# A change to a kernel

A Trainium2 kernel in Tile. Each change is traced through the code before it is run; then its result is given, and at the end why.

## The inputs

From the reference program:

~~~python
kernel_name = 'mk_adaln_d2_jaxref_r8_c41b63'
~~~

The reference program's inputs, by name, type and shape:

~~~text
L0_attn_x: float32 [8, 512, 128]
L0_attn_Wq: float32 [128, 128]
L0_attn_bq: float32 [128]
L0_attn_Aq: float32 [8, 128]
L0_attn_Bq: float32 [128, 8]
L0_attn_Wk: float32 [128, 128]
L0_attn_bk: float32 [128]
L0_attn_Ak: float32 [8, 128]
L0_attn_Bk: float32 [128, 8]
L0_attn_Wv: float32 [128, 128]
L0_attn_bv: float32 [128]
L0_attn_Av: float32 [8, 128]
L0_attn_Bv: float32 [128, 8]
L0_attn_Wo: float32 [128, 128]
L0_attn_bo: float32 [128]
L0_attn_Ao: float32 [8, 128]
L0_attn_Bo: float32 [128, 8]
L0_ffn_w_router: float32 [8, 128]
L0_ffn_W1: float32 [8, 512, 128]
L0_ffn_b1: float32 [8, 512]
L0_ffn_W2: float32 [8, 128, 512]
L0_ffn_b2: float32 [8, 128]
L0_ffn_Ws1: float32 [512, 128]
L0_ffn_bs1: float32 [512]
L0_ffn_Ws2: float32 [128, 512]
L0_ffn_bs2: float32 [128]
L0_c: float32 [8, 128]
L0_wmod: float32 [128, 768]
L1_attn_conv_w: float32 [128, 1, 4]
L1_attn_conv_b: float32 [128]
L1_attn_Win: float32 [128, 80]
L1_attn_b_in: float32 [80]
L1_attn_Wout: float32 [16, 128]
L1_attn_b_out: float32 [128]
L1_attn_A_log: float32 [16]
L1_ffn_dw_kernel: float32 [128, 1, 3]
L1_ffn_dw_bias: float32 [128]
L1_ffn_pw_w: float32 [128, 128]
L1_ffn_pw_b: float32 [128]
L1_ffn_router_w: float32 [8, 128]
L1_ffn_router_b: float32 [8]
L1_ffn_expert_w: float32 [8, 128, 128]
L1_ffn_expert_b: float32 [8, 128]
L1_ffn_out_w: float32 [128, 128]
L1_ffn_out_b: float32 [128]
L1_ffn_norm_w: float32 [128]
L1_ffn_ff_down_w: float32 [32, 128]
L1_ffn_ff_down_b: float32 [32]
L1_ffn_ff_up_w: float32 [128, 32]
L1_ffn_ff_up_b: float32 [128]
L1_c: float32 [8, 128]
L1_wmod: float32 [128, 768]
~~~

## The kernel

This version passes the check below. Parts that the changes do not touch are left out, as marked.

~~~python
import math
from contextlib import ExitStack
import concourse.bass as bass
import concourse.tile as tile
from concourse import mybir
from concourse.masks import make_identity
from concourse._compat import with_exitstack
from concourse.bass import IndirectOffsetOnAxis
FP = mybir.dt.float32
I32 = mybir.dt.int32
U32 = mybir.dt.uint32
AF = mybir.ActivationFunctionType
ALU = mybir.AluOpType
AX = mybir.AxisListType
PSUM = bass.MemoryType.PSUM
B, S, D = 8, 512, 128
P = 128
NC4 = S // P
NT = B * NC4
NE, NF = 8, 4
# ... lines 21 to 25 left out
BLK = 256
PB = (6, 2)
PC = tuple(n * NC4 for n in PB)
CAP = tuple(n * S for n in PB)
NBLK = tuple(2 * n * S // BLK + NE - 1 for n in PB)
def home(b):
    return (0, b) if b < PB[0] else (1, b - PB[0])
# ... lines 33 to 44 left out
        self.engine, self.pin = engine, pin
# ... lines 46 to 69 left out
):
    nc = tc.nc
    V, A, G, T, Q = nc.vector, nc.scalar, nc.gpsimd, nc.tensor, nc.sync
    const = ctx.enter_context(tc.tile_pool(name="const", bufs=1))
    stat = ctx.enter_context(tc.tile_pool(name="stat", bufs=4))
# ... lines 75 to 77 left out
        return const.tile(shape, FP, tag=name, name=name)
# ... lines 79 to 81 left out
    for b in range(B):
        xb = ct([P, NC4, D], f"x{b}")
        nc.sync.dma_start(out=xb, in_=x_in[b].rearrange("(c p) d -> p c d", p=P))
        xs.append(xb)
    ident = ct([P, P], "ident")
# ... lines 87 to 117 left out
    def col(name, i=0, n=1):
        a = COLS[name][0] + i
        return pc[:, a : a + n]
# ... lines 121 to 124 left out
    tri = ct([P, NE, NE], "tri")
# ... lines 126 to 128 left out
    ones = ct([P, P], "ones")
    V.memset(ones, 1.0)
    before = ct([P, P], "before")
# ... lines 132 to 158 left out
    ga_rows = ct([P, B, D], "ga_rows")
# ... lines 160 to 162 left out
    with tc.tile_pool(name="ps0", bufs=3, space=PSUM) as ps0:
# ... lines 164 to 217 left out
    def modulate(dst, pt, mod, ks, kc, b):
        A.activation(
# ... lines 220 to 222 left out
            bias=mod[:, ks, b : b + 1],
            scale=mod[:, kc, b : b + 1],
# ... lines 225 to 240 left out
    def ranks(p, pool, on):
        shape = [P, NC4, NE, NE]
        pj = p.unsqueeze(2).to_broadcast(shape)
        pe = p.unsqueeze(3).to_broadcast(shape)
        gt = pool.tile(shape, FP, tag="rk_gt", name="rk_gt", bufs=1)
        eq = pool.tile(shape, FP, tag="rk_eq", name="rk_eq", bufs=1)
        V.tensor_tensor(gt, pj, pe, ALU.is_gt)
        V.tensor_tensor(eq, pj, pe, ALU.is_equal)
        G.tensor_tensor(eq, eq, tri.unsqueeze(1).to_broadcast(shape), ALU.mult)
        on.tensor_tensor(gt, gt, eq, ALU.add)
        rk = pool.tile([P, NC4, NE], FP, tag="rk", name="rk")
        if on is V:
            V.tensor_reduce(rk, gt, AX.X, ALU.add)
        else:
            folded(rk, gt)
        return rk
    def bc8(t):
        return t.unsqueeze(2).to_broadcast([P, NC4, NE])
    def root_begin(r, var, eps, scale=None, on=None):
# ... lines 260 to 273 left out
    dram = ctx.enter_context(tc.tile_pool(name="rows", bufs=1, space=bass.MemoryType.DRAM))
    x_rows = [dram.tile([NE * CAP[h], D], FP, tag=f"x_rows{h}", name=f"x_rows{h}") for h in range(2)]
    y_rows = [dram.tile([NBLK[h] * BLK, D], FP, tag=f"y_rows{h}", name=f"y_rows{h}") for h in range(2)]
    g_rows = [dram.tile([NE, S], FP, tag=f"g_rows{b}", name=f"g_rows{b}") for b in range(B)]
# ... lines 278 to 287 left out
    pin = tc.keep_in_program_order
    V, A, G, Q = (InOrder(e, pin) for e in (V, A, G, Q))
# ... lines 290 to 292 left out
    with tc.tile_pool(name="at", bufs=2) as at, tc.tile_pool(name="sc", bufs=4, space=PSUM) as psc, tc.tile_pool(
        name="mx", bufs=2, space=PSUM
    ) as pmx:
# ... lines 296 to 303 left out
        def pair(name):
            return pmx.tile([P, 2, S], FP, tag="mx", name=name)
        def bank(name):
            return psc.tile([P, NC4, P], FP, tag="sc", name=name)
        def flat(ps):
            return ps.rearrange("p c t -> p (c t)")
# ... lines 310 to 340 left out
        def values(b):
            ht = batch[b]["ht"]
            ps = bank("pv")
# ... lines 344 to 385 left out
        def scores(t, half):
# ... lines 387 to 389 left out
            for i in range(2):
                j = 2 * half + i
                r = 32 * j
                ps = flat(bank("ps"))
                pin(
                    T.matmul(
                        ps, lhsT=kt[r : r + 32, kc * P : (kc + 1) * P], rhs=qt[r : r + 32, :], start=True, stop=True
# ... lines 397 to 405 left out
        def weigh(g, qc):
            b, m = g // 4, g % 4
            q = slice(P * qc, P * qc + P)
            ps = bank("av")
# ... lines 410 to 436 left out
        def channels_back(b):
# ... lines 438 to 443 left out
            wo = at.tile([P, D], FP, tag="wo", name="wo")
# ... lines 445 to 456 left out
        after = {}
# ... lines 458 to 496 left out
        def tokens(b, step):
# ... lines 498 to 504 left out
            elif step <= NC4:
# ... lines 506 to 508 left out
                A.activation(
# ... lines 510 to 512 left out
                    bias=chosen["nm"][:, c : c + 1],
                    scale=rs2[:, b * NC4 + c : b * NC4 + c + 1],
# ... lines 515 to 528 left out
        def route(b):
            h, j = home(b)
            hh, i4 = half[h], slice(NC4 * j, NC4 * j + NC4)
# ... lines 532 to 539 left out
        def choose(b, step):
            h, j = home(b)
            hh, i4 = half[h], slice(NC4 * j, NC4 * j + NC4)
# ... lines 543 to 549 left out
            elif step == 2:
                sm = stat.tile([P, NC4], FP, tag="sm4", name="sm4")
                V.tensor_reduce(sm, pr, AX.X, ALU.add)
                V.reciprocal(sm, sm)
                G.tensor_tensor(pr, pr, bc8(sm), ALU.mult)
            elif step == 3:
                chosen["rk"] = ranks(pr, fr, G)
            else:
                rk = chosen.pop("rk")
                sel = chosen[b] = fr.tile([P, NC4, NE], FP, tag="sel", name="sel")
                V.tensor_scalar(sel, rk, 2.0, None, ALU.is_lt)
                which = hh["which"][:, :, i4, :]
                for k in range(2):
                    V.tensor_scalar(which[:, k, :, :], rk, float(k), None, ALU.is_equal)
                G.tensor_tensor(hh["gate"][:, i4, 0:NE], sel, pr, ALU.mult)
                tmp = fr.tile([P, 2, NC4, NE], FP, tag="tmp", name="tmp")
                G.tensor_tensor(tmp, which, pr.unsqueeze(1).to_broadcast([P, 2, NC4, NE]), ALU.mult)
                folded(hh["gates"][:, :, i4], tmp)
        def place(b, step):
            h, j = home(b)
            hh, i4 = half[h], slice(NC4 * j, NC4 * j + NC4)
            if step == 0:
                sel = chosen[b]
                ps = bank("pcount")
                counts = [ps[:, k, 0 : NC4 * NE] for k in range(2)]
                for m, dst in zip((before, ones), counts):
                    pin(T.matmul(dst, lhsT=m, rhs=sel.rearrange("p c e -> p (c e)"), start=True, stop=True))
                cnt = fr.tile([P, 2, NC4 * NE], FP, tag="cnt", name="cnt")
                A.copy(cnt, ps[:, 0:2, 0 : NC4 * NE])
                chosen["cnt"] = cnt
            elif step == 1:
                cnt = chosen.pop("cnt")
                ahead, tot = (cnt[:, k, :].rearrange("p (c e) -> p e c", e=NE) for k in range(2))
                nxt = hh["next"]
# ... lines 584 to 587 left out
            else:
                inc = chosen.pop("inc")
                tmp = fr.tile([P, 2, NC4, NE], FP, tag="tmp", name="tmp")
                at_e = inc.rearrange("p e c -> p c e").unsqueeze(1).to_broadcast([P, 2, NC4, NE])
                G.tensor_tensor(tmp, hh["which"][:, :, i4, :], at_e, ALU.mult)
                folded(hh["xrows"][:, :, i4], tmp)
                ux = chosen["ux", b] = fr.tile([P, 2, NC4], U32, tag="ux", name="ux")
                G.tensor_copy(ux, hh["xrows"][:, :, i4])
        def scatter(b, n):
            h, _ = home(b)
# ... lines 598 to 608 left out
        def table(h, step):
            hh, n, j = half[h], NBLK[h], CAP[h] // BLK
            shape = [P, n, NE]
            def tt(m, name):
                return fr.tile([P, NBLK[0] * NE], FP, tag=name, name=name, bufs=1)[:, 0:m]
            if step == 0:
                own = stat.tile([P, NE], FP, tag="own", name="own")
                V.scalar_tensor_tensor(own, count[:, 0:NE], -float(CAP[h]), hh["next"], ALU.mult, ALU.add)
                cmp = tt(NE * j, "cmp").rearrange("p (e j) -> p e j", j=j)
                steps = stat.tile([P, CAP[0] // BLK], FP, tag="steps", name="steps")[:, 0:j]
                V.tensor_scalar(steps, count[:, 0:j], float(BLK), None, ALU.mult)
                V.tensor_tensor(
                    cmp,
                    own.unsqueeze(2).to_broadcast([P, NE, j]),
                    steps.unsqueeze(1).to_broadcast([P, NE, j]),
                    ALU.is_gt,
                )
                ends = stat.tile([P, NE], FP, tag="ends", name="ends")
                V.tensor_reduce(ends, cmp, AX.X, ALU.add)
                cmp = tt(NE * NE, "cmp").rearrange("p (e j) -> p e j", j=NE)
                V.tensor_tensor(cmp, ends.unsqueeze(1).to_broadcast([P, NE, NE]), tri, ALU.mult)
                ahead = stat.tile([P, NE], FP, tag="ahead", name="ahead")
                V.tensor_reduce(ahead, cmp, AX.X, ALU.add)
                V.tensor_tensor(ends, ends, ahead, ALU.add)
                V.tensor_scalar(ahead, ahead, float(BLK), None, ALU.mult)
                V.scalar_tensor_tensor(hh["shift"], count[:, 0:NE], -float(CAP[h]), ahead, ALU.mult, ALU.add)
                blocks["ends"] = ends
            elif step == 1:
                cmb = blocks["cmb"] = tt(n * NE, "cmb").rearrange("p (n e) -> p n e", e=NE)
                V.tensor_tensor(
                    cmb,
                    count[:, 0:n].unsqueeze(2).to_broadcast(shape),
                    blocks.pop("ends").unsqueeze(1).to_broadcast(shape),
# ... lines 642 to 644 left out
                V.tensor_reduce(of, cmb, AX.X, ALU.add)
                V.tensor_scalar(of, of, float(NE - 1), None, ALU.min)
                V.tensor_copy(hh["of"], of)
                V.tensor_tensor(
                    cmb, of.unsqueeze(2).to_broadcast(shape), count[:, 0:NE].unsqueeze(1).to_broadcast(shape), ALU.is_equal
                )
            elif step == 2:
                wide = tt(n * NE, "wide").rearrange("p (n e) -> p n e", e=NE)
                V.tensor_tensor(wide, blocks["cmb"], hh["shift"].unsqueeze(1).to_broadcast(shape), ALU.mult)
                row0 = tt(n, "of")
                V.tensor_reduce(row0, wide, AX.X, ALU.add)
                V.scalar_tensor_tensor(row0, count[:, 0:n], float(BLK), row0, ALU.mult, ALU.subtract)
                V.tensor_scalar(row0, row0, float(NE * CAP[h] - BLK), None, ALU.min)
                V.tensor_copy(hh["row0"], row0)
            else:
                f = step - 3
                wide = tt(n * NE, "wide").rearrange("p (n e) -> p n e", e=NE)
                b1 = col("b1", 0, NE * NF).rearrange("p (e f) -> p f e", f=NF)
                G.tensor_tensor(wide, blocks["cmb"], b1[:, f : f + 1, :].to_broadcast(shape), ALU.mult)
                folded(hh["bias"][:, :, f], wide)
        def rows_back(h):
            hh = half[h]
            shape = [P, 2, PC[h], NE]
            tmp = fr.tile([P, 2 * PC[0] * NE], FP, tag="tmph", name="tmph", bufs=1)[:, 0 : 2 * PC[h] * NE]
            tmp = tmp.rearrange("p (k c e) -> p k c e", k=2, e=NE)
            V.tensor_tensor(
                tmp, hh["which"], hh["shift"].unsqueeze(1).unsqueeze(1).to_broadcast(shape), ALU.mult
            )
            yr = stat.tile([P, 2, PC[0]], FP, tag="yr", name="yr", bufs=1)[:, :, 0 : PC[h]]
            V.tensor_reduce(yr, tmp, AX.X, ALU.add)
            V.tensor_tensor(hh["yrows"], yr, hh["xrows"], ALU.add)
        def fill(h, i, n):
            wide = x_rows[h].rearrange("(p r) d -> p (r d)", p=P).rearrange("p (k s) -> p k s", s=P)
            Q.dma_start(out=wide[:, i : i + n, :], in_=zeros.unsqueeze(1).to_broadcast([P, n, P]))
        fills = [(h, i) for h in range(2) for i in range(0, NE * CAP[h] * D // P // P, 16)]
        for k, (h, i) in enumerate(fills):
            at_slot(2 * k, lambda h=h, i=i: fill(h, i, 16))
        steps = [(tokens, i) for i in range(NC4 + 2)] + [(turn,), (route,)]
        steps += [(choose, i) for i in range(5)] + [(place, i) for i in range(3)] + [(scatter, i) for i in range(2 * NC4)]
        when_slot = (51, 54, 55, 56, 57, 58, 62, 64, 66, 68, 70, 72, 76, 78, 80, 82)
        when_slot += tuple(84 + 2 * i for i in range(2 * NC4))
        for b in range(B - 1):
            for (do, *args), s in zip(steps, when_slot):
                at_slot(32 * b + s, lambda do=do, b=b, args=args: do(b, *args))
        for i in range(TABLE):
            at_slot(32 * PB[0] + 52 + (4 * i if i < 3 else 2 * i + 6), lambda i=i: table(0, i))
        def slot(s):
# ... lines 692 to 698 left out
            for do in after.get(s, []):
                do()
# ... lines 701 to 703 left out
        def when(t, do, *args):
            events.setdefault(t, []).append(lambda: do(*args))
        def lt(shape, name, tag=None, bufs=1):
            return lw.tile(shape, FP, tag=tag or name, name=name, bufs=bufs)
        def b4(b):
            return slice(NC4 * b, NC4 * b + NC4)
        shared, turned = {}, {}
        def routed(h, i):
            def fetch(it):
                e, r = (
                    nc.values_load(
# ... lines 715 to 718 left out
                        skip_runtime_bounds_check_because="held to the last one by a minimum",
                    )
                    for name, most in (("of", NE - 1), ("row0", NE * CAP[h] - BLK))
# ... lines 722 to 724 left out
                Q.dma_start(out=it["xg"], in_=x_rows[h][bass.ds(r, BLK), :].rearrange("(c p) d -> p c d", p=P))
                it["w1"] = fr.tile([P, NF * P], FP, tag="w1b", name="w1b", bufs=3)
                Q.dma_start(out=it["w1"], in_=w1t[:, bass.ds(e, 1), :].rearrange("p o f -> p (o f)"))
            def fetch_2(it):
                it["w2"] = fr.tile([P, NF, D], FP, tag="w2b", name="w2b", bufs=3)
                Q.dma_start(
# ... lines 731 to 733 left out
            def turn_in(it):
                ps = bank("pxt")
                for c in range(2):
                    pin(T.transpose(ps[:, c, :], it["xg"][:, c, :], ident))
                it["x"] = fw.tile([P, BLK], FP, tag="xt", name="xt")
                V.tensor_copy(it["x"], flat(ps)[:, 0:BLK])
            def leave(it, py):
                yb = fw.tile([P, 2, D], FP, tag="yb", name="yb", bufs=3)
                A.copy(yb, py[:, 0:2, :])
                Q.dma_start(
                    out=y_rows[h][BLK * i : BLK * (i + 1), :].rearrange("(c p) d -> p c d", p=P), in_=yb
                )
            return {
# ... lines 747 to 751 left out
                "bias": lambda f: half[h]["bias"][:, i, f : f + 1],
            }
        def everyone(b, i):
            h, j = home(b)
            hh = half[h]
            def fetch(it):
                if i == 0:
                    turned[b] = fw.tile([P, S], FP, tag="hl", name="hl", bufs=3)
                    Q.dma_start(out=turned[b], in_=h_chan[b])
                it["w1"], it["w2"] = ws1, ws2
                it["x"] = turned[b][:, BLK * i : BLK * (i + 1)]
            def turn_in(it):
                pg = bank("pgt")
                c0 = NC4 * j + 2 * i
                for c in range(2):
                    pin(T.transpose(pg[0 : NE + 1, c, :], hh["gate"][:, c0 + c, :], ident))
                it["gt"] = fw.tile([NE + 1, BLK], FP, tag="gt", name="gt", bufs=3)
                V.tensor_copy(it["gt"], flat(pg)[0 : NE + 1, 0:BLK])
            def first(it, py):
                for c in range(2):
                    pin(
                        T.matmul(
                            py[:, c, :],
                            lhsT=it["gt"][:, c * P : (c + 1) * P],
                            rhs=b2_sb,
                            start=(c == 0),
                            stop=False,
                            skip_group_check=True,
                        )
                    )
            def leave(it, py):
                if i == 0:
                    shared[b] = lt([P, NC4, D], "sh", bufs=B)
                A.copy(shared[b][:, 2 * i : 2 * i + 2, :], py[:, 0:2, :])
            it = {
                "fetch": fetch,
                "fetch_2": lambda it: None,
                "turn_in": turn_in,
                "leave": leave,
                "bias": lambda f: col("bs1", f),
                "shared": True,
            }
            it["first"] = lambda py: first(it, py)
            return it
        def up(it):
            ph = pair("ph").rearrange("p a (b t) -> p (a b) t", t=BLK)
            for f in range(NF):
                pin(T.matmul(ph[:, f, :], lhsT=it["w1"][:, f * P : (f + 1) * P], rhs=it["x"], start=True, stop=True))
            it["hid"] = fw.tile([P, NF, BLK], FP, tag="hid", name="hid")
            for f in range(NF):
                A.activation(it["hid"][:, f, :], ph[:, f, :], AF.Gelu_apprx_tanh, bias=it["bias"](f))
        def down(it):
            py = bank("pyb")
# ... lines 805 to 819 left out
        def gather(b, n):
            c, k = n // 2, n % 2
            h, j = home(b)
            if n == 0:
                gathered[b] = lt([P, 2, NC4, D], "yg", bufs=3)
# ... lines 825 to 832 left out
        def combine(b):
            h, j = home(b)
            acc, yg = shared[b], gathered.pop(b)
# ... lines 836 to 841 left out
            V.tensor_tensor(acc, acc, sb_rows[:, b : b + 1, :].to_broadcast([P, NC4, D]), ALU.mult)
            V.tensor_tensor(xs[b], xs[b], acc, ALU.add)
            stats(xs[b], mv3, b)
        k1 = {}
        def row_tiles(src, dst):
            for b0 in range(0, B, 4):
                pg = bank("prow")
                for b in range(b0, b0 + 4):
                    pin(
                        T.matmul(
                            pg[:, b - b0, :], lhsT=src[:, b : b + 1].to_broadcast([P, P]), rhs=ident, start=True, stop=True
                        )
                    )
                A.copy(dst[b0 // 4], pg)
        def fours(rows):
            return [rows[:, b0 : b0 + 4, :] for b0 in range(0, B, 4)]
        def scaled_rows(k, c, dst):
            g = stat.tile([P, B], FP, tag="mag", name="gcol")
            V.tensor_scalar(g, mod1[:, k, :], col(c), None, ALU.mult)
            row_tiles(g, fours(dst))
        def norm_row():
            pg = bank("pnw")
            pin(T.matmul(pg[:, 0, :], lhsT=col("norm_w").to_broadcast([P, P]), rhs=ident, start=True, stop=True))
            k1["nw"] = lt([P, D], "nw")
            A.copy(k1["nw"], pg[:, 0, :])
        def states_1():
            rep = lt([16, 8, 16], "rep")
            V.tensor_copy(rep, ident[0:16, 0:16].unsqueeze(1).to_broadcast([16, 8, 16]))
            pr = flat(bank("prep"))
            pin(
                T.matmul(
                    pr[:, 0 : 6 + D], lhsT=rep.rearrange("n b m -> n (b m)"), rhs=ssm_sb, start=True, stop=True
                )
            )
            sr = k1["sr"] = lt([P, 6 + D], "sr")
            V.tensor_copy(sr, pr[:, 0 : 6 + D])
            hm = lt([P, 2], "hm")
            V.tensor_reduce(hm, ident.rearrange("p (s h n) -> p h s n", h=2, n=16), AX.XY, ALU.add)
# ... lines 880 to 889 stand in the diff
                c = slice(16 * h, 16 * h + 16)
                V.tensor_copy(wip[:, 0, h, c], win_sb[:, 0:16])
                for k in (1, 2):
                    two = win_sb[:, 32 * k - 16 : 32 * k + 16].rearrange("p (n two) -> p n two", two=2)
# ... lines 894 to 900 stand in the diff
            small = k1["small"] = lt([P, 1], "small")
            V.tensor_scalar(small, an, -A_EPS, None, ALU.is_gt)
            large = lt([P, 1], "large")
            V.tensor_scalar(large, small, -1.0, 1.0, ALU.mult, ALU.add)
            asm = k1["asm"] = lt([P, 1], "asm")
            V.tensor_mul(asm, an, small)
            inva = k1["inva"] = lt([P, 1], "inva")
# ... lines 908 to 925 stand in the diff
                V.tensor_scalar(pwk[:, t, :], l1w_sb[:, 0, :], col("dw_k", t), None, ALU.mult)
            pp = flat(bank("ppb"))
            pin(T.matmul(pp[:, 0:1], lhsT=l1w_sb[:, 0, :], rhs=col("dw_bias"), start=True, stop=True))
            pwb = k1["pwb"] = lt([P, 1], "pwb")
            V.tensor_add(pwb, pp[:, 0:1], col("pw_b"))
        held = {}
        def centre(b, mv, rs, v):
            r = rs[:, b4(b)]
            root_end(r, v)
            nm = stat.tile([P, NC4], FP, tag="nm", name="nm")
            V.scalar_tensor_tensor(nm, mv[:, b4(b), 0], -1.0, r, ALU.mult, ALU.mult)
            xh = lt([P, NC4, D], "xh", bufs=2)
            for c in range(NC4):
                A.activation(
                    xh[:, c, :], xs[b][:, c, :], AF.Identity, bias=nm[:, c : c + 1], scale=r[:, c : c + 1]
                )
            return xh
        def channels(b, xh, ks, kc, lead, tail):
            hq = lt([P, S + 2], "hq", bufs=3)
            if lead:
                G.memset(hq[:, 0:lead], 0.0)
            if tail:
                G.memset(hq[:, lead + S : lead + S + tail], 0.0)
            pt = bank("ptn")
            for c in range(NC4):
# ... lines 951 to 957 stand in the diff
            held["xh", b] = centre(b, mv3, rs3, held.pop(("v3", b)))
            G.tensor_tensor(xs[b], xs[b], gab_rows[:, b : b + 1, :].to_broadcast([P, NC4, D]), ALU.add)
        def ssm_channels(b):
            held["hp", b] = channels(b, held.pop(("xh", b)), 0, 1, 1, 1)
        def ssm_conv(b):
            hp, n = held.pop(("hp", b)), S - 1
            xc = lt([P, S], "xc", bufs=2)
            G.memset(xc[:, n:S], 0.0)
            V.tensor_scalar(xc[:, 0:n], hp[:, 0:n], col("conv_w", 0), col("conv_b"), ALU.mult, ALU.add)
            for k in range(1, 4):
                V.scalar_tensor_tensor(
                    xc[:, 0:n], hp[:, k : k + n], col("conv_w", k), xc[:, 0:n], ALU.mult, ALU.add
                )
            held["xc", b] = xc
# ... lines 972 to 1049 stand in the diff
                    T.matmul(
                        py[:, c, :], lhsT=held["ci"][r, c * P : (c + 1) * P], rhs=wo[r, :], start=True, stop=True
# ... lines 1052 to 1057 stand in the diff
            held["v4", b] = root_begin(rs4[:, b4(b)], mv4[:, b4(b), 1], 1e-5)
        def ffn_centre(b):
            held["xh", b] = centre(b, mv4, rs4, held.pop(("v4", b)))
            G.tensor_tensor(xs[b], xs[b], cb_rows[:, b : b + 1, :].to_broadcast([P, NC4, D]), ALU.add)
        def ffn_channels(b):
            held["hq", b] = channels(b, held.pop(("xh", b)), 3, 4, 2, 0)
        def ffn_pointwise(b):
            hq = held.pop(("hq", b))
            pw = flat(bank("pw"))
            for t in range(3):
                pin(T.matmul(pw, lhsT=k1["pwk"][:, t, :], rhs=hq[:, t : t + S], start=(t == 0), stop=(t == 2)))
            x1 = flat(lt([P, NC4, D], "x1", tag="sh", bufs=B))
            sl = lt([P, S], "sl", tag="xc", bufs=2)
            A.activation(sl, pw, AF.Silu, bias=k1["pwb"])
            G.tensor_tensor(x1, hq[:, 2 : S + 2], sl, ALU.add)
            x1s[b] = x1
        def ffn_logits(b):
            x1 = x1s[b]
            pl = bank("pl1")
            for c in range(NC4):
                pin(
                    T.matmul(
                        pl[:, c, 0:NE], lhsT=x1[:, c * P : (c + 1) * P], rhs=wrout_sb[:, 1, :], start=True, stop=True
                    )
                )
# ... lines 1083 to 1098 stand in the diff
        def ffn_gates_out(b):
            pg = flat(bank("pgt1"))
            for c in range(NC4):
                pin(T.transpose(pg[0:NE, c * P : (c + 1) * P], ffn[b]["gate"][:, c, :], ident))
# ... lines 1103 to 1121 stand in the diff
                pin(
                    T.matmul(
                        ffn[b]["r"][:, c, :],
                        lhsT=x[:, c * P : (c + 1) * P],
                        rhs=w,
                        start=(start and c == 0),
                        stop=stop,
                        skip_group_check=True,
                    )
                )
        def expert_in(b, e):
            pe = flat(bank("pe"))
            pin(T.matmul(pe, lhsT=l1w_sb[:, 2 + e, :], rhs=x1s[b], start=True, stop=True))
            ye = ek.tile([P, S], FP, tag="ye", name="ye", bufs=5)
            A.activation(ye, pe, AF.Silu, bias=col("eb", e))
# ... lines 1137 to 1151 stand in the diff
            f["ss"] = stat.tile([P, NC4], FP, tag="ss4", name="ss4")
            sq = ek.tile([P, D], FP, tag="sq", name="sq", bufs=1)
            for c in range(NC4):
                A.activation(sq, f["r"][:, c, :], AF.Square, accum_out=f["ss"][:, c : c + 1])
        def rms_root(b):
            f = ffn[b]
            f["rr"] = stat.tile([P, NC4], FP, tag="rr4", name="rr4")
            f["v"] = root_begin(f["rr"], f["ss"], 1e-6, 1.0 / D)
        def rms_scale(b):
            f = ffn[b]
            root_end(f["rr"], f["v"])
            h2 = f["h2"] = ek.tile([P, NC4, D], FP, tag="h2", name="h2", bufs=1)
            for c in range(NC4):
                V.scalar_tensor_tensor(h2[:, c, :], f["r"][:, c, :], f["rr"][:, c : c + 1], k1["nw"], ALU.mult, ALU.mult)
        def rms_turn(b):
            f = ffn[b]
            pt = bank("ph2")
            for c in range(NC4):
                pin(T.transpose(pt[:, c, :], f["h2"][:, c, :], ident))
            f["h2t"] = flat(lt([P, NC4, D], "h2t", tag="sh", bufs=B))
            A.copy(f["h2t"], flat(pt))
            f["diag"] = ek.tile([P, D], FP, tag="diag", name="diag", bufs=4)
            V.tensor_scalar(f["diag"], ident, mod1[:, 5, b : b + 1], None, ALU.mult)
            f["up"] = ek.tile([32, D], FP, tag="futg", name="futg", bufs=4)
            V.tensor_tensor(f["up"], fut_sb, mpads[b // 4][0:32, b % 4, :], ALU.mult)
        def ff_down(b):
            f = ffn[b]
            pf = flat(bank("pf"))
            pin(T.matmul(pf[0:32, :], lhsT=fdt_sb, rhs=f["h2t"], start=True, stop=True))
            f["ff"] = ek.tile([32, S], FP, tag="ff", name="ff", bufs=4)
            A.activation(f["ff"], pf[0:32, :], AF.Gelu, bias=fdb_sb)
        def ff_up(b):
            f = ffn[b]
            pu = bank("pu")
            for c in range(NC4):
                q = slice(c * P, (c + 1) * P)
                pin(
                    T.matmul(
                        pu[:, c, :], lhsT=f["h2t"][:, q], rhs=f["diag"], start=(c == 0), stop=False, skip_group_check=True
                    )
                )
            for c in range(NC4):
                q = slice(c * P, (c + 1) * P)
                pin(
                    T.matmul(
                        pu[:, c, :], lhsT=f["ff"][:, q], rhs=f["up"], start=False, stop=True, skip_group_check=True
                    )
                )
            V.tensor_add(xs[b], xs[b], pu)
            Q.dma_start(out=out[b].rearrange("(c p) d -> p c d", p=P), in_=xs[b])
        work = [routed(0, i) for i in range(NBLK[0])]
        work += [everyone(b, i) for b in range(B) for i in range(BLK // P)]
        work += [routed(1, i) for i in range(NBLK[1])]
        n = len(work)
        last = B - 1
        for (do, *args), t in zip(steps, (7, 9, 9, 10, 10, 11, 12, *range(13, 30))):
            when(t, do, last, *args)
        for i in range(TABLE):
            when(22 + i, table, 1, i)
        when(21, rows_back, 0)
        when(29, rows_back, 1)
        when(6, row_tiles, mod1[:, 2, :], fours(ga_rows))
        when(7, scaled_rows, 2, "b_out", gab_rows)
        when(13, row_tiles, mod0[:, 5, :], fours(sb_rows))
        when(14, scaled_rows, 5, "ff_up_b", cb_rows)
        when(10, row_tiles, mod1[:, 5, :], mpads[0:2])
        when(11, norm_row)
        when(23, states_1)
        when(26, states_2)
        when(28, pointwise)
# ... lines 1222 to 1273 stand in the diff
        LAST = 2 * STEPS + 8
        at_slot(LAST - 3, lambda: work[0]["fetch"](work[0]))
        at_slot(LAST - 2, lambda: (work[0]["fetch_2"](work[0]), work[1]["fetch"](work[1])))
        at_slot(LAST - 1, lambda: (work[1]["fetch_2"](work[1]), work[2]["fetch"](work[2])))
        for s in range(min(after), LAST):
            slot(s)
        ate_cm.__exit__(None, None, None)
        lw_cm = tc.tile_pool(name="lw", bufs=1, reuse_waits="tile")
        lw = lw_cm.__enter__()
        fw_cm = tc.tile_pool(name="fw", bufs=2, reuse_waits="tile")
        fw = fw_cm.__enter__()
        slots = iter(range(LAST, max(after) + 1))
        for i in range(-1, n + 1):
# ... lines 1287 to 1293 left out
            if 0 <= i + 1 < n:
                work[i + 1]["turn_in"](work[i + 1])
            if 0 <= i < n:
                up(work[i])
            if 0 <= i < n - 3:
                work[i + 3]["fetch"](work[i + 3])
            if i >= 1:
                down(work[i - 1])
            if 0 <= i < n - 2:
                work[i + 2]["fetch_2"](work[i + 2])
            if i < n:
                for do in events.pop(i, []):
                    do()
# ... lines 1307 to 1310 left out
        er_cm = tc.tile_pool(name="er", bufs=1, side="right", reuse_waits="tile")
        er = er_cm.__enter__()
        for t in sorted(events):
            for do in events[t]:
                do()
# ... lines 1316 to 1318 left out
def kernel(**inputs):
# ... lines 1320 to 1331 left out
    columns = {
        "bq": q("bq"), "bk": q("bk"), "bv": q("bv"), "bo": q("bo"), "bs2": f("bs2"), "conv_b": s("conv_b"),
# ... lines 1334 to 1336 left out
        "conv_w": s("conv_w").reshape(D, 4), "dw_k": g("dw_kernel").reshape(D, 3),
    }
    b_in = s("b_in")
    arrays = {
# ... lines 1341 to 1343 left out
        "lora": np.stack([q("A" + n) for n in "qkvo"] + [q("B" + n).T for n in "qkvo"], axis=1),
# ... lines 1345 to 1361 left out
    feeds, args = {}, []
    for name, v in arrays.items():
        v = np.ascontiguousarray(v)
        feeds[f"in_{name}"] = v
        args.append(nc.dram_tensor(f"in_{name}", v.shape, mybir.dt.from_np(v.dtype), kind="ExternalInput").ap())
    args.append(nc.dram_tensor("out_0", (B, S, D), FP, kind="ExternalOutput").ap())
    with tile.TileContext(nc) as tc:
        tile_adaln_two_blocks(tc, *args)
    r = run(nc, [feeds], core_ids=[0])
    return r.results[0]["out_0"]
~~~

## The check

Each version is built for the chip and then run in the instruction-level simulator with its race detector on. The run must end, and the outputs must be finite and agree with the reference within bounds. A version can fail by a data race, a semaphore race, a deadlock, NaN or inf, wrong values, a read of memory that it has not written, or a refusal by the build. The simulator fills memory that was never written with NaN and refuses most reads of bytes that still belong to an earlier tile. Tile gives a tile its slot at its first write; tiles of one tag take their slots in the order in which the code first writes them, while other ready work may be reordered; a deadlock over slots is found when the kernel is built.

## Change 1, to the kernel above

~~~diff
--- before.py
+++ after.py
@@ -880,10 +880,10 @@
             wop = k1["wop"] = lt([P, 2, D], "wop")
             for h in range(2):
                 V.tensor_scalar(wop[:, h, :], sr[:, 6:], hm[:, h : h + 1], None, ALU.mult)
-            bias = k1["bias"] = lt([P, 2, 3], "sbias")
-            V.tensor_copy(bias[:, 0, 0:1], sr[:, 1:2])
-            V.tensor_add(bias[:, 0, 1:3], sr[:, 2:5:2], sr[:, 3:6:2])
-            V.tensor_scalar(bias[:, 0, 1:3], bias[:, 0, 1:3], 0.5, None, ALU.mult)
+            bias = k1["bias"] = lt([P, 3], "sbias")
+            V.tensor_copy(bias[:, 0:1], sr[:, 1:2])
+            V.tensor_add(bias[:, 1:3], sr[:, 2:5:2], sr[:, 3:6:2])
+            V.tensor_scalar(bias[:, 1:3], bias[:, 1:3], 0.5, None, ALU.mult)
             wip = k1["wip"] = lt([P, 3, 2, 32], "wip")
             V.memset(wip, 0.0)
             for h in range(2):
@@ -894,7 +894,7 @@
                     V.tensor_add(wip[:, k, h, c], two[:, :, 0], two[:, :, 1])
                     V.tensor_scalar(wip[:, k, h, c], wip[:, k, h, c], 0.5, None, ALU.mult)
         def states_2():
-            sr, wip, bias = k1["sr"], k1["wip"], k1["bias"]
+            sr = k1["sr"]
             an = k1["an"] = lt([P, 1], "an")
             A.activation(an, sr[:, 0:1], AF.Exp)
             V.tensor_scalar(an, an, -1.0, None, ALU.mult)
@@ -908,18 +908,6 @@
             V.scalar_tensor_tensor(inva, an, large, small, ALU.mult, ALU.add)
             V.reciprocal(inva, inva)
             V.tensor_mul(inva, inva, large)
-            taps = k1["taps"] = lt([P, 4, 3, 2, 32], "taps")
-            for t in range(4):
-                V.tensor_scalar(taps[:, t, :, :, :], wip, col("conv_w", t), None, ALU.mult)
-            pb = flat(bank("pcb"))
-            for k in range(3):
-                for h in range(2):
-                    pin(
-                        T.matmul(
-                            pb[0:32, k : k + 1], lhsT=wip[:, k, h, :], rhs=col("conv_b"), start=(h == 0), stop=(h == 1)
-                        )
-                    )
-            V.tensor_add(bias[0:32, 1, :], bias[0:32, 0, :], pb[0:32, 0:3])
         def pointwise():
             pwk = k1["pwk"] = lt([P, 3, D], "pwk")
             for t in range(3):
@@ -951,7 +939,8 @@
                 pin(T.transpose(pt[:, c, :], xh[:, c, :], ident))
             modulate(hq[:, lead : lead + S], pt, mod1, ks, kc, b)
             return hq
-        PAIRS = (PB[0] // 2, PB[1] // 2)
+        GB = B // 2
+        GR = 32 * GB // 2
         def ssm_root(b):
             held["v3", b] = root_begin(rs3[:, b4(b)], mv3[:, b4(b), 1], 1e-5)
         def ssm_centre(b):
@@ -972,78 +961,66 @@
         def ssm_project(h, s):
             if s == 0:
                 for name in ("dl", "bi", "ci"):
-                    held[name] = lt([P, S], name)[0 : 32 * PAIRS[h], :]
-                    if h == 1:
-                        G.memset(held[name][:, S - 1 : S], 0.0)
-            steps, n = [], S
+                    held[name] = lt([GR, S], name)
+            ps = flat(bank("pj"))
             for i in range(2):
-                b = h * PB[0] + 2 * s + i
-                if h == 0:
-                    steps.append((k1["wip"][:, :, i, :], held.pop(("xc", b))))
-                else:
-                    n = S - 1
-                    hp = held.pop(("hp", b))
-                    steps += [(k1["taps"][:, t, :, i, :], hp[:, t : t + n]) for t in range(4)]
-            ps = flat(bank("pj"))
-            for t, (w, x) in enumerate(steps):
+                xc = held.pop(("xc", h * GB + 2 * s + i))
                 for k in range(3):
                     pin(
                         T.matmul(
-                            ps[32 * k : 32 * k + 32, 0:n],
-                            lhsT=w[:, k, :],
-                            rhs=x,
-                            start=(t == 0),
-                            stop=(t == len(steps) - 1),
+                            ps[32 * k : 32 * k + 32, :],
+                            lhsT=k1["wip"][:, k, i, :],
+                            rhs=xc,
+                            start=(i == 0),
+                            stop=(i == 1),
                         )
                     )
             for k, name in enumerate(("dl", "bi", "ci")):
-                A.copy(held[name][32 * s : 32 * s + 32, 0:n], ps[32 * k : 32 * k + 32, 0:n])
-        def both(h, do):
-            q = 32 * PAIRS[h]
-            if h == 0:
-                do(slice(0, S), k1["bias"][0:q, 0, :])
+                A.copy(held[name][32 * s : 32 * s + 32, :], ps[32 * k : 32 * k + 32, :])
+        def chained(name, tag=None):
+            held[name] = lt([GR, S], name, tag=tag)
+            return held[name]
+        def of_states(name, i=0):
+            return k1[name][0:GR, i : i + 1]
+        def chain_1(h, step):
+            dl = held["dl"]
+            if step == 0:
+                V.tensor_scalar(dl, dl, of_states("bias"), None, ALU.add)
+                u = chained("u")
+                V.scalar_tensor_tensor(u, dl, -1.0, dl, ALU.mult, ALU.min)
             else:
-                do(slice(0, S - 1), k1["bias"][0:q, 1, :])
-                do(slice(S - 1, S), k1["bias"][0:q, 0, :])
-        def chained(h, name):
-            held[name] = lt([P, S], name)[0 : 32 * PAIRS[h], :]
-            return held[name]
-        def of_states(h, name):
-            return k1[name][0 : 32 * PAIRS[h], :]
-        def chain_1(h):
-            dl = held["dl"]
-            both(h, lambda c, b: V.tensor_scalar(dl[:, c], dl[:, c], b[:, 0:1], None, ALU.add))
-            u = chained(h, "u")
-            V.scalar_tensor_tensor(u, dl, -1.0, dl, ALU.mult, ALU.min)
-            A.activation(u, u, AF.Exp)
-            A.activation(u, u, AF.Ln, bias=ones[0 : 32 * PAIRS[h], 0:1])
-        def chain_2(h):
+                u = held["u"]
+                A.activation(u, u, AF.Exp)
+                A.activation(u, u, AF.Ln, bias=ones[0:GR, 0:1])
+        def chain_2(h, step):
             dl, u = held["dl"], held["u"]
-            V.scalar_tensor_tensor(dl, dl, 0.0, u, ALU.max, ALU.add)
-            ab = chained(h, "ab")
-            A.activation(ab, dl, AF.Exp, scale=of_states(h, "an"))
-            da = chained(h, "da")
-            G.tensor_scalar(da, dl, of_states(h, "asm"), None, ALU.mult)
-            ts = chained(h, "ts")
-            G.tensor_scalar(ts, da, 1.0 / 6.0, 0.5, ALU.mult, ALU.add)
-            G.tensor_tensor(ts, ts, da, ALU.mult)
-            G.tensor_scalar(ts, ts, 1.0, of_states(h, "small"), ALU.add, ALU.mult)
+            if step == 0:
+                V.scalar_tensor_tensor(dl, dl, 0.0, u, ALU.max, ALU.add)
+                da = chained("da")
+                G.tensor_scalar(da, dl, of_states("asm"), None, ALU.mult)
+                ts = chained("ts")
+                G.tensor_scalar(ts, da, 1.0 / 6.0, 0.5, ALU.mult, ALU.add)
+                G.tensor_tensor(ts, ts, da, ALU.mult)
+                G.tensor_scalar(ts, ts, 1.0, of_states("small"), ALU.add, ALU.mult)
+            else:
+                A.activation(chained("ab"), dl, AF.Exp, scale=of_states("an"))
         def chain_3(h):
-            bs = chained(h, "bs")
-            V.tensor_scalar(bs, held["ab"], -1.0, of_states(h, "inva"), ALU.add, ALU.mult)
+            bs = chained("bs", "da")
+            V.tensor_scalar(bs, held["ab"], -1.0, of_states("inva"), ALU.add, ALU.mult)
             V.tensor_add(bs, bs, held["ts"])
-            bi = held["bi"]
-            both(h, lambda c, b: V.scalar_tensor_tensor(bs[:, c], bi[:, c], b[:, 1:2], bs[:, c], ALU.add, ALU.mult))
+            V.scalar_tensor_tensor(bs, held["bi"], of_states("bias", 1), bs, ALU.add, ALU.mult)
         def chain_4(h):
-            hh = held["u"]
+            hh, ci = held["u"], held["ci"]
             V.tensor_tensor_scan(hh, held["ab"], held["bs"], 0.0, ALU.mult, ALU.add)
-            ci = held["ci"]
-            both(h, lambda c, b: V.scalar_tensor_tensor(ci[:, c], ci[:, c], b[:, 2:3], hh[:, c], ALU.add, ALU.mult))
+            V.scalar_tensor_tensor(ci, ci, of_states("bias", 2), hh, ALU.add, ALU.mult)
+        def out_weights(h):
+            for b in range(h * GB, h * GB + GB):
+                r = slice(32 * (b % GB // 2), 32 * (b % GB // 2) + 32)
+                wo = held["wo", b] = lt([P, D], "wo1", bufs=GB)
+                G.tensor_tensor(wo[r, :], k1["wop"][r, b % 2, :], ga_rows[r, b, :], ALU.mult)
         def ssm_out(b):
-            h, j = home(b)
-            r = slice(32 * (j // 2), 32 * (j // 2) + 32)
-            wo = lt([P, D], "wo1", bufs=2)
-            V.tensor_tensor(wo[r, :], k1["wop"][r, j % 2, :], ga_rows[r, b, :], ALU.mult)
+            r = slice(32 * (b % GB // 2), 32 * (b % GB // 2) + 32)
+            wo = held.pop(("wo", b))
             py = bank("py1")
             for c in range(NC4):
                 pin(
@@ -1052,6 +1029,7 @@
                     )
                 )
             V.tensor_add(xs[b], xs[b], py)
+        def ssm_stats(b):
             stats(xs[b], mv4, b)
         x1s, ffn = {}, {}
         def ffn_root(b):
@@ -1083,16 +1061,31 @@
             lg = stat.tile([P, NC4, NE], FP, tag="prob", name="lg")
             V.tensor_tensor(lg, pl[:, :, 0:NE], rb_sb.unsqueeze(1).to_broadcast([P, NC4, NE]), ALU.add)
             ffn[b] = {"lg": lg}
-        def ffn_gates(b):
+        def ffn_ranks(b):
+            lg = ffn[b]["lg"]
+            shape = [P, NC4, NE, NE]
+            pj, pe = lg.unsqueeze(2).to_broadcast(shape), lg.unsqueeze(3).to_broadcast(shape)
+            gt = ffn[b]["gt"] = lw.tile(shape, FP, tag="rk_gt", name="rk_gt", bufs=2)
+            eq = ffn[b]["eq"] = lw.tile(shape, FP, tag="rk_eq", name="rk_eq", bufs=2)
+            V.tensor_tensor(eq, pj, pe, ALU.is_equal)
+            G.tensor_tensor(eq, eq, tri.unsqueeze(1).to_broadcast(shape), ALU.mult)
+            V.tensor_tensor(gt, pj, pe, ALU.is_gt)
+        def ffn_chosen(b):
             f = ffn[b]
-            lg = f["lg"]
-            rk = ranks(lg, lw, V)
-            z = stat.tile([P, NC4, NE], FP, tag="ex", name="z")
+            lg, gt = f["lg"], f.pop("gt")
+            V.tensor_tensor(gt, gt, f.pop("eq"), ALU.add)
+            rk = f["rk"] = lt([P, NC4, NE], "rk", bufs=4)
+            V.tensor_reduce(rk, gt, AX.X, ALU.add)
+            z = f["z"] = lt([P, NC4, NE], "z", bufs=4)
             V.scalar_tensor_tensor(z, rk, 2.0, lg, ALU.is_lt, ALU.mult)
             sm = stat.tile([P, NC4], FP, tag="sm4", name="sm4")
             V.tensor_reduce(sm, z, AX.X, ALU.add)
             V.scalar_tensor_tensor(z, lg, 2.0, bc8(sm), ALU.mult, ALU.subtract)
-            A.activation(z, z, AF.Tanh, scale=0.5)
+        def ffn_tanh(b):
+            A.activation(ffn[b]["z"], ffn[b]["z"], AF.Tanh, scale=0.5)
+        def ffn_gates(b):
+            f = ffn[b]
+            z, rk = f.pop("z"), f.pop("rk")
             V.tensor_scalar(z, z, 1.0, 0.5, ALU.add, ALU.mult)
             gate = f["gate"] = stat.tile([P, NC4, NE], FP, tag="gate1", name="gate1")
             V.scalar_tensor_tensor(gate, rk, 2.0, z, ALU.is_lt, ALU.mult)
@@ -1103,19 +1096,17 @@
             gt = lt([NE, S], "gt1", bufs=2)
             A.copy(gt, pg[0:NE, :])
             Q.dma_start(out=g_rows[b], in_=gt)
-        def ffn_spread(b):
-            ffn[b]["g"] = []
-            for i in range(0, NE, 2):
-                gb = er.tile([P, 2, S], FP, tag="gb", name="gb", bufs=5)
-                Q.dma_start(out=gb, in_=g_rows[b][i : i + 2, :].partition_broadcast(P))
-                ffn[b]["g"].append(gb)
-        def sums_on_pool(b):
-            return b >= 3
+        def ffn_spread(b, i):
+            g = ffn[b].setdefault("g", [])
+            gb = er.tile([P, 2, S], FP, tag="gb", name="gb", bufs=5)
+            Q.dma_start(out=gb, in_=g_rows[b][2 * i : 2 * i + 2, :].partition_broadcast(P))
+            g.append(gb)
+        def sums_before(b):
+            return b < B - 1
         def ffn_residual(b):
             f = ffn[b]
             xb = ek.tile([P, S], FP, tag="x1b", name="x1b", bufs=2)
             A.activation(xb, x1s[b], AF.Identity, bias=col("out_b"))
-            f["r"] = pair("r").rearrange("p a (c d) -> p (a c) d", d=D)[:, 0:NC4, :]
             f["xb"] = xb
         def add_up(b, x, w, start, stop):
             for c in range(NC4):
@@ -1137,15 +1128,22 @@
             ffn[b]["ye", e] = ye
         def expert_gate(b, e):
             f = ffn[b]
-            t = f["t", e] = er.tile([P, S], FP, tag="t", name="t", bufs=4)
+            t = f["t", e] = er.tile([P, S], FP, tag="t", name="t", bufs=5)
             V.tensor_tensor(t, f.pop(("ye", e)), f["g"][e // 2][:, e % 2, :], ALU.mult)
-            if e % 2 == 1 and sums_on_pool(b):
-                G.tensor_tensor(t, f.pop(("t", e - 1)), t, ALU.add)
+            if sums_before(b):
+                n = 1
+                while n < 4 and (e + 1) % (2 * n) == 0:
+                    G.tensor_tensor(t, f.pop(("t", e - n)), t, ALU.add)
+                    n *= 2
+        def all_eight(b):
+            V.tensor_tensor(ffn[b]["t", NE - 1], ffn[b].pop(("t", 3)), ffn[b]["t", NE - 1], ALU.add)
+        def sum_begin(b):
+            f = ffn[b]
+            f["r"] = pair("r").rearrange("p a (c d) -> p (a c) d", d=D)[:, 0:NC4, :]
+            add_up(b, f.pop("xb"), ident, True, False)
         def expert_sum(b, e):
             f = ffn[b]
-            if e == 0:
-                add_up(b, f.pop("xb"), ident, True, False)
-            if ("t", e) in f and (e % 2 == 1 or not sums_on_pool(b)):
+            if ("t", e) in f:
                 add_up(b, f.pop(("t", e)), l1w_sb[:, 1, :], False, e == NE - 1)
         def rms_squares(b):
             f = ffn[b]
@@ -1222,52 +1220,60 @@
         t0 = NBLK[0] + 1
         for k in range(2 * PC[0]):
             when(t0 + (3 * k) // 10, gather, k // 8, k % 8)
-        for b, t in enumerate((36, 38, 41, 43, 46, 48)):
-            when(t, combine, b)
-            when(t + 1, ssm_root, b)
-            when(t + 2, ssm_centre, b)
-            when(t + 3, ssm_channels, b)
-            when(t + 4, ssm_conv, b)
-            if b % 2:
-                when(t + 5, ssm_project, 0, b // 2)
-        for i, do in enumerate((chain_1, chain_2, chain_3, chain_4)):
-            when(54 + i, do, 0)
-        lead_in = (ffn_root, ffn_centre, ffn_channels, ffn_pointwise, ffn_logits, ffn_gates, ffn_gates_out)
-        for b in range(PB[0]):
-            t = 58 + b // 2
-            when(t, ssm_out, b)
-            for i, do in enumerate(lead_in):
-                when(t + 1 + i + (b // 2 if i > 3 else 0), do, b)
+        normal = (combine, ssm_root, ssm_centre, ssm_channels, ssm_conv)
+        lead_in = (
+            (0, ssm_out), (1, ssm_stats), (2, ffn_root), (3, ffn_centre), (4, ffn_channels), (5, ffn_pointwise),
+            (7, ffn_logits), (8, ffn_ranks), (9, ffn_chosen), (10, ffn_tanh), (11, ffn_gates), (12, ffn_gates_out),
+        )
+        def chain(h, t, every):
+            for i, (do, *args) in enumerate(((chain_1, 0), (chain_1, 1), (chain_2, 0), (chain_2, 1), (chain_3,), (chain_4,))):
+                when(t + every * i, do, h, *args)
+        for b, t in enumerate((36, 38, 40, 42, 45, 47)):
+            for i, do in enumerate(normal):
+                when(t + i, do, b)
+        when(44, ssm_project, 0, 0)
+        when(47, ssm_project, 0, 1)
+        when(40, out_weights, 0)
+        chain(0, 48, 1)
+        when(56, ssm_project, 1, 0)
+        for b in range(GB):
+            for i, do in lead_in:
+                when(54 + b // 2 + i, do, b)
         for k in range(2 * PC[1]):
-            when(n + 1 + k, gather, PB[0] + k // 8, k % 8)
-        for b, t in ((6, n + 11), (7, n + 20)):
-            when(t, combine, b)
-            when(t + 1, ssm_root, b)
-            when(t + 2, ssm_centre, b)
-            when(t + 4, ssm_channels, b)
-        when(n + 27, ssm_project, 1, 0)
-        for i, do in enumerate((chain_1, chain_2, chain_3, chain_4)):
-            when(n + 28 + 2 * i, do, 1)
-        for b in range(PB[0], B):
-            t = n + 36 + 2 * (b - PB[0])
-            when(t, ssm_out, b)
-            for i, do in enumerate(lead_in):
-                when(t + 1 + i, do, b)
-        base = [n + 3 + NE * b for b in range(B)]
+            when(n + 1 + k // 2, gather, PB[0] + k // 8, k % 8)
+        for b, t in ((6, n + 6), (7, n + 10)):
+            for i, do in enumerate(normal):
+                when(t + i, do, b)
+        when(n + 5, out_weights, 1)
+        when(n + 16, ssm_project, 1, 1)
+        chain(1, n + 17, 1)
+        for b in range(GB, B):
+            for i, do in lead_in:
+                when(n + 23 + (0, 1, 5, 9)[b - GB] + i, do, b)
+        base = [n + 4 + NE * b for b in range(B)]
         for b in range(B):
             t = base[b]
-            when(max(t - 3, n + 3), ffn_spread, b)
+            for i in range(NE // 2):
+                when(max(t - 3 + 2 * i, n), ffn_spread, b, i)
+            when(t - 1, ffn_residual, b)
             for e in range(NE):
-                if e == 0:
-                    when(t, ffn_residual, b)
                 when(t + e, expert_in, b, e)
                 when(t + e + 2, expert_gate, b, e)
-                when(t + e + 4, expert_sum, b, e)
-            when(t + 12, rms_squares, b)
-            when(t + 13, rms_root, b)
-            when(t + 14, rms_scale, b)
-            when(t + 16, rms_turn, b)
-        for bs, t in ((range(4), base[3] + 18), (range(4, 7), base[6] + 17), ((7,), base[7] + 17)):
+            if sums_before(b):
+                when(t + 11, all_eight, b)
+                when(t + 13, sum_begin, b)
+                when(t + 13, expert_sum, b, NE - 1)
+                late = 14
+            else:
+                when(t + 2, sum_begin, b)
+                for e in range(NE):
+                    when(t + e + 4, expert_sum, b, e)
+                late = 12
+            when(t + late, rms_squares, b)
+            when(t + late + 1, rms_root, b)
+            when(t + late + 2, rms_scale, b)
+            when(t + late + 4, rms_turn, b)
+        for bs, t in ((range(4), base[3] + 20), (range(4, 7), base[6] + 20), ((7,), base[7] + 18)):
             for b in bs:
                 when(t, ff_down, b)
                 when(t + 1 + (b - bs[0]), ff_up, b)
~~~

### Trace

1. The hunks, in order.
   - `states_1`: `sbias` shrinks from [P,2,3] to [P,3].
   - `states_2`: drops `taps`, the `pcb` bank and the second bias row.
   - `GB`=4 and `GR`=64 replace `PAIRS`.
   - `ssm_project` and the chains: groups of four batches; `dl`, `bi`, `ci`, `u`, `ab`, `ts`, `da` are [64,512]; `bs` shares tag `da`.
   - `out_weights`: tag `wo1`, 4 slots, on `G`. `ssm_stats` is split off.
   - `ffn_ranks`, `ffn_chosen`, `ffn_tanh`, `ffn_gates`: tags `rk_gt` and `rk_eq` (2 slots), `rk` and `z` (4).
   - `ffn_spread(b, i)`: one `gb` tile per call, read from `g_rows[b]`.
   - `expert_gate`, `all_eight`, `sum_begin`, `expert_sum`: `t` gets 5 slots; the `mx` PSUM pair `r` is taken later.
   - The schedule: new event times throughout.

2. Event numbers. `NBLK` is (2·6·512/256+7, 2·2·512/256+7) = (31, 15). `work` holds 31 + 8·2 + 15, so n = 62. Events with t < 62 are emitted in the main loop, the others by `for t in sorted(events)`. Within one t, registration order holds.

3. Bias and `wip`. The columns of `bias` are 0, 1 and 2, all written in `states_1` at t=23, and `of_states("bias", i)` reads those. Who still reads `taps` or `bias[:, 1, :]`? The new project and chain code reads neither. The full `conv_b` now enters in `ssm_conv` for every batch, so the tap bias is not lost. Closed.

4. Slots of `xc` (2). `ssm_conv` falls at 40, 42, 44, 46, 49, 51 for b=0..5. `ssm_project(0,0)` is at 44, but it is registered after the loop that registers `ssm_conv(2)` at 44. So `G.memset(xc[:, n:S], 0.0)` for b=2 asks for a third slot before the reader of b=0 stands in the code. Is that a cycle? The reader is a TensorE matmul. It needs `xc` of b=0 and 1, `wip`, and a `sc` bank whose earlier readers are all emitted before `ssm_conv(2)`. `ssm_centre(3)`, which stands between, puts work on V, A and G only. The A copies out of `pj` follow `ssm_centre(3)` on A, yet the release of `xc` needs only the matmuls. No edge leads back from those matmuls to the memset if `pin` orders each engine by itself; the body of `pin` is not printed. No cycle shows.
   Last trips: conv 4 and 5 at 49 and 51 precede project (1,0) at 56; conv 6 and 7 at 72 and 76 precede (1,1) at 78. The `sl` tiles of the same tag are at 59 and 60, then from 90.

5. Group tiles. `ssm_project(0,0)` writes rows 0–31 and `(0,1)` at 47 writes rows 32–63, so all 64 rows exist before `chain_1` at 48. `project(1,0)` at 56 takes new `dl`, `bi`, `ci`; the last reads of the old `ci` are `ssm_out` at 54 and 55. `bs` in tag `da` waits for `da`, whose last reader, on G, is emitted at `chain_2` step 0. Each `start` matmul for k covers its own 32-partition quadrant; the Trainium skill's PSUM page keeps groups in different quadrants of one bank independent. `out_weights` at 40 writes four `wo` tiles, popped at 54 and 55; the next four come at 67. Rows r of the product stay on one quadrant for all operands. Closed.

6. The lead-in. For b=0 and 1: `ssm_out` 54, stats 55, root 56, centre 57, channels 58, pointwise 59, logits 61, ranks 62, chosen 63, tanh 64, gates 65, `ffn_gates_out` 54+12 = 66. For b=2 and 3 each is one later. `rk_gt` with two slots: at 63 `ffn_chosen` of 0 and 1 is registered before `ffn_ranks` of 2 and 3, so the readers stand first. The same holds for `xh` at 58 and `hq` at 59.

7. The gate rows. The only printed writer of `g_rows[b]` is `Q.dma_start(out=g_rows[b], in_=gt)` in `ffn_gates_out`, at 66 for b=0. The reader is `Q.dma_start(out=gb, in_=g_rows[b][2 * i : 2 * i + 2, :].partition_broadcast(P))`. Does each read follow the write? `base[0]` = n+4 = 66, and the call is `when(max(t - 3 + 2 * i, n), ffn_spread, b, i)`:
   - i=0: max(63, 62) = 63
   - i=1: 65
   - i=2: 67
   - i=3: 69

   Two of the four reads, at 63 and 65, stand before the write at 66.

8. Could something stop these two calls earlier, or order them later? `ffn[0]` exists from `ffn_logits` at 61, so `setdefault` works and Python raises nothing. `er` is open, since events from 62 on run after it. Dependencies come from accesses in code order, so a later write to `g_rows[0]` can only be made to wait for the read. Both DMAs are on Q, which is kept in program order, so the read goes out first.
   The old schedule for comparison: gates out at 58+7 = 65, and spread at max(n, n+3) = 65, registered later. It closed with nothing to spare, and the new clamp `n` removes that guard while gates out has moved to 66.
   `g_rows[0]` is a `rows` tile with its own tag, made for this purpose; no printed line fills it. Rows 0–3 are therefore read never written, for experts 0 to 3 of batch 0.

9. Other batches. b=1: `base` 74, first spread 71, gates out 66. b=4: `base` 98, first spread 95, gates out 62+23+0+12 = 97. That is again too early: i=0 at 95 precedes 97, while i=1 at 97 follows by registration. b=5: first spread 103, out 98. b=6: 111 against 102. b=7: 119 against 106. So b=0 and b=4 are both hit.

10. Expert sums. For b<7: e=1 adds t0 into t1, e=3 folds 0..3, e=7 folds 4..7, and `all_eight` at t+11 adds t3 into t7. `expert_sum(b, 7)` at t+13 closes the group with stop true. The highest number of live `t` tiles inside one batch is about four, against 5 slots. The partial sum t3 stays while the next batch's gates start at t+10; its `all_eight` stands at t+11, so the overlap is short. No fault is shown here.

11. Weighing. The `xc` order at 44 is a possible hazard with no cycle found. The reads of `g_rows[0]` at 63 and 65, before the write at 66, are certain on every schedule. The forecast is a refused or NaN-filled read of unwritten DRAM rows; a NaN in the output would be only its consequence.

Verdict before the run: it reads memory that it has not written, or goes out of bounds (chance of passing: 4 in 100).

### Result

The version produced NaN or inf.

~~~text
NonfiniteError: g_rows0_277 has 131072 nan elements, 100%
~~~

## Trying a fix

Step 7 found this fault: the 131072 NaN elements of `g_rows0` are the 128 × 2 × 512 that one broadcast delivers from two unwritten rows. Batch 4, caught in step 9, has the same slip. The repair starts each batch's spreads at its `base`, event 66 or 98.

~~~diff
--- before.py
+++ after.py
@@ -1255,5 +1255,5 @@
             t = base[b]
             for i in range(NE // 2):
-                when(max(t - 3 + 2 * i, n), ffn_spread, b, i)
+                when(t + 2 * i, ffn_spread, b, i)
             when(t - 1, ffn_residual, b)
             for e in range(NE):
~~~

Batch 0 now spreads from 66, registered after `ffn_gates_out` at 66; batch 4 spreads from 98, after 97. Each pair still arrives two events before `expert_gate` first reads it. Later fetches put no new strain on the five `gb` slots, and `er` is open by then. The recounted `t`, `x1b`, `mx` and `sh` slots close too. What remains is a second fault behind the NaN, in unprinted helpers or in values never yet compared. Chance of passing: 88 in 100.

The patched version passed the check.

The run confirms the cause for batch 0 and shows no further fault behind it; batch 4 was mended in the same line, and neither place was tested alone. The patched version was not run on a chip. The patch cures the fault. It gives up the three-event head start of the first fetch, and delays the other fetches too, also for batches 1, 2, 3, 5, 6 and 7, whose gates were out in time. No further place shows.

## Why change 1 failed

The deciding rule, that a read emitted first does not wait for a later write, comes from Tile's tracking of accesses in code order; the event times and the order on Q come from the code. Before the change, batch 0 was protected only by registration order within event 65. Batch 4 had a wide margin: its gates went out at 69 and its first spread stood at 94. The result on a chip would be wrong too: the gates taken by these reads would be whatever the DRAM held. That was not run.

The trace in hindsight. The predicted cause was right; the simulator reported it as NaN on the read itself. Steps 7 and 8 decided it, by setting 63 and 65 against 66 and noting that Q stays in program order.

Step 9's second place, batch 4, was not reached by the failing run; in the patched version its first read, at 98, follows the write at 97. The doubt of step 4 rested partly on the unprinted body of `pin`. The patched version keeps `ssm_conv` of b=2 and `ssm_project(0, 0)` both at 44 in the same registration order, and passes, so that order makes no deadlock.

To carry over. When a change moves event times in a hand-written schedule, compute for each DRAM buffer the slot of its writer and of its earliest reader, for every batch and each piece of a split read, and check that each read's slot, with any clamp applied, is later than the writer's, or is the same slot with the write registered first.
